# A change to a kernel

A Trainium2 kernel in Tile for eight cores. Each change is traced through the code before it is run; then its result is given, and at the end why.

## The inputs

From the reference program:

~~~python
kernel_name = 'mk_seq_postln_d1_jaxref_r4_d93ed7'
~~~

The reference program's inputs, by name, type and shape, before any split over the cores:

~~~text
L0_attn_x: bfloat16 [2, 2048, 256]
L0_attn_w_dw: bfloat16 [256, 3]
L0_attn_w_pw: bfloat16 [256, 256]
L0_attn_w_qkv: bfloat16 [768, 256]
L0_attn_w_o: bfloat16 [256, 256]
L0_attn_w_gate: bfloat16 [256, 256]
L0_attn_b_gate: bfloat16 [256]
L0_attn_ln_g: bfloat16 [256]
L0_attn_ln_b: bfloat16 [256]
L0_attn_w_moe_gate: bfloat16 [4, 256]
L0_attn_w1: bfloat16 [4, 1024, 256]
L0_attn_b1: bfloat16 [4, 1024]
L0_attn_w2: bfloat16 [4, 256, 1024]
L0_attn_b2: bfloat16 [4, 256]
L0_ffn_W_router: bfloat16 [256, 8]
L0_ffn_b_router: bfloat16 [8]
L0_ffn_W1: bfloat16 [8, 256, 1024]
L0_ffn_b1: bfloat16 [8, 1024]
L0_ffn_W2: bfloat16 [8, 1024, 256]
L0_ffn_b2: bfloat16 [8, 256]
~~~

## The kernel

This version passes the check below. Parts that the changes do not touch are left out, as marked.

~~~python
import numpy as np
import ml_dtypes
import concourse.bass as bass
from concourse import mybir
from concourse.libnrt import PhysicalAddress, logical_to_physical_core_id
from concourse.kernels.custom_comms.operand import get_peer_info
BF = mybir.dt.bfloat16
F32 = mybir.dt.float32
I32 = mybir.dt.int32
U32 = mybir.dt.uint32
ACT = mybir.ActivationFunctionType
ALU = mybir.AluOpType
AX = mybir.AxisListType
ENGT = mybir.EngineType
NOSYNC = mybir.DependencyInfo(mybir.DependencyClass.NoSync, mybir.DependencyReason.DATA)
ALL8 = [list(range(8))]
NPBF = ml_dtypes.bfloat16
T = 512
NB = 4
D = 256
HB = 2
HT = 256
def input_shard_spec():
    return {
        "L0_attn_w1": (("core_a", "core_b"), "hbm", None),
        "L0_attn_w2": (("core_a", "core_b"), None, "hbm"),
    }
def _tables():
    inv = 1.0 / 10000.0 ** (np.arange(0, 16, 2, dtype=np.float64) / 16)
    pos = np.arange(2048, dtype=np.float64)
    th = pos[None, :] * inv[:, None]
    d = np.arange(128)
    i = (d % 16) // 2
# ... lines 34 to 42 left out
    bd = bd.reshape(128, 136)
    causal = (np.arange(128)[:, None] <= np.arange(128)[None, :]).astype(np.float32)
    ident = np.eye(128)
    z = np.zeros((128, 128))
    rot = np.zeros((128, 128))
    for q in range(64):
        rot[2 * q + 1, 2 * q] = -1.0
        rot[2 * q, 2 * q + 1] = 1.0
    id2 = np.concatenate([ident, rot], axis=1)
    con1 = np.concatenate(
        [np.tile(causal, (1, 4)), np.tile((causal - 1) * 1e30, (1, 4)), bd, bd], axis=1
    )
    con2 = np.concatenate(
        [
            z, ident, z,
            np.triu(np.ones((128, 128)), 1),
            np.ones((128, 128)),
            np.arange(1, 257)[None, :].repeat(128, 0),
            np.stack([np.arange(1, 129), np.zeros(128)], 1)[:, None, :].repeat(8, 1).reshape(128, 16),
            np.stack([np.arange(129, 257), np.zeros(128)], 1)[:, None, :].repeat(8, 1).reshape(128, 16),
        ],
        axis=1,
    )
    even = ((d // 16) % 2 == 0).astype(np.float32)
    conf = np.concatenate([ident, np.arange(8)[None, :].repeat(128, 0)], axis=1).astype(np.float32)
    pc = np.zeros((8, 128, 12), np.float32)
    for p in range(8):
        pc[p, :, 0] = 0.0 if p % 4 == 0 else 1.0
        pc[p, :, 1] = 1.0 - pc[p, :, 0]
        pc[p, :, 2] = even
        pc[p, :, 3] = 1 - even
        for r in range(8):
            pc[p, :, 4 + r] = 1.0 if (r // 4 == p // 4 and r < p) else 0.0
    return cs.astype(NPBF), id2.astype(NPBF), con1.astype(NPBF), con2.astype(NPBF), conf, pc
def _peer(arm, q):
    ph = logical_to_physical_core_id(arm.logical - arm.logical % 8 + q, arm.node_id_4)
    return PhysicalAddress.from_phys(ph, node_id=arm.node_id_4)
def _engines(src, dst):
    return bin(get_peer_info(src, dst).peer_dma_mask).count("1")
def kernel(tc, ins, outs):
    from contextlib import ExitStack
    with ExitStack() as es:
        _body(tc, ins, outs, es)
def _body(tc, ins, outs, es):
    nc = tc.nc
    V, S, G, PE = nc.vector, nc.scalar, nc.gpsimd, nc.tensor
# ... lines 89 to 94 left out
    pc_d = nc.inline_tensor(pc_np.reshape(8 * 128, 12), name="pc_tab")
    cp = es.enter_context(tc.sbuf_pool(name="cp", bufs=1))
    wk = es.enter_context(tc.sbuf_pool(name="wk", bufs=2))
    ps = es.enter_context(tc.psum_pool(name="ps", bufs=1))
    def ct(shape, dt, name, tag=None):
        return cp.tile(shape, dt, name=name, tag=tag or name)
    def wt(shape, dt, name, tag=None, bufs=2):
        return wk.tile(shape, dt, name=name, tag=tag or name, bufs=bufs)
    def pmm(shape, dt=F32):
        return ps.tile(shape, dt, name="mm", tag="mm", bufs=3)
    def ptr(shape, dt=BF):
        return ps.tile(shape, dt, name="tr", tag="tr", bufs=3)
    def pacc(shape, dt=F32):
        return ps.tile(shape, dt, name="acc", tag="acc", bufs=1)
    def pfa(shape, dt=F32):
        return ps.tile(shape, dt, name="fa", tag="fa", bufs=1)
    def behind(m, first):
        tc.add_manual_dep(m.ins, first.ins.name, NOSYNC, reason="first write of the bank")
    pid = nc.sync.partition_id()
    x = ins["L0_attn_x"].rearrange("b t d -> (b t) d")
# ... lines 115 to 160 left out
    br_b = ct([128, 8], BF, "br_b")
    nc.sync.dma_start(out=br_b[:], in_=ins["L0_ffn_b_router"].rearrange("(a d) -> a d", a=1).to_broadcast([128, 8]))
    ident = idt[:, 0:128]
    rot = idt[:, 128:256]
    cmask = con1[:, 0:512]
    negm = con1[:, 512:1024]
    bd2 = con1[:, 1024:1296]
    ones_r0 = con1[:, 0:128]
    id0 = con2[:, 0:384]
    tri = con2[:, 384:512]
    ones128 = con2[:, 512:640]
    iota1 = con2[:, 640:896]
    tokc = con2[:, 896:928].rearrange("p (a e two) -> p a e two", a=2, two=2)
    identf = conf[:, 0:128]
# ... lines 175 to 185 left out
    for _ in range(10):
        PE.matmul(wu[:], zbf[:, 0:128], zbf[:], start=True, stop=True)
    wdf = ct([128, 2, 3], F32, "wdf")
    V.tensor_copy(wdf[:], wdw[:])
    wpd = ct([128, 3, 2, D], BF, "wpd")
    tp = ptr([128, 2, 2, 128])
    for k in range(2):
        for b in range(2):
            PE.transpose(tp[:, k, b, :], wpn[:, b, k * 128 : k * 128 + 128], ident)
    for k in range(2):
        for j in range(3):
            src = tp[:, k].rearrange("p b t -> p (b t)")
            if (k * 3 + j) % 2 == 0:
                V.tensor_scalar(wpd[:, j, k, :], src, wdf[:, k, j : j + 1], None, ALU.mult)
            else:
                S.activation(wpd[:, j, k, :], src, ACT.Copy, scale=wdf[:, k, j : j + 1])
    wqT = ct([128, 2, 768], BF, "wqT", "wqT")
    wrT = ct([128, 2, 512], BF, "wrT")
    def qkw(which):
        lo = which * 2
        for mat, dst, eng in ((ident, wqT, V.tensor_copy), (rot, wrT, S.copy)):
            if which == 2 and mat is rot:
                continue
            tp = ptr([128, 2, 2, 128], F32)
            for k in range(2):
                for b in range(2):
                    PE.matmul(tp[:, k, b, :], wqn[:, lo + b, k * 128 : k * 128 + 128], mat, start=True, stop=True)
            eng(dst[:, :, lo * 128 : lo * 128 + 256], tp[:].rearrange("p k b t -> p k (b t)"))
# ... lines 214 to 238 left out
    W8a = ct([128, 8, 1024], BF, "W8a")
    W8b = ct([128, 8, 1024], BF, "W8b")
    def share(i):
        tp = ptr([128, 1024])
        if i == 0:
            for k in range(2):
                for fb in range(4):
                    PE.transpose(tp[:, k * 512 + fb * 128 : k * 512 + fb * 128 + 128], w1s[:, fb, k * 128 : k * 128 + 128], ident)
        else:
            for fb in range(4):
                for k in range(2):
                    PE.transpose(tp[:, fb * 256 + k * 128 : fb * 256 + k * 128 + 128], w2s[:, k, fb * 128 : fb * 128 + 128], ident)
        V.tensor_copy(wsh[:, i, 0:512], tp[:, 0:512])
        S.copy(wsh[:, i, 512:1024], tp[:, 512:1024])
    def share_send(i):
        dst = (W8a, W8b)[i]
        with tc.collective(replica_groups=ALL8, shared_outs=[dst[:]], sems=1) as cc:
            inc = cc.remote_dma_broadcast_einops(dst[:], wsh[:, i, :], remote_sem=cc.sems[0], repeat="R p f -> S p R f")
            cc.wait_inc(cc.sems[0], inc, acquire=[dst[:]])
# ... lines 258 to 291 left out
        p_ = pacc([128, D])
# ... lines 293 to 302 left out
    def state(n):
        p_ = pacc([128, 2, 136])
        for c in range(2):
            for b in range(n):
                PE.matmul(p_[:, c, :], kt[:, b, c * 128 : c * 128 + 128], va[:, b, c * 8 : c * 8 + 8, :].rearrange("p h m -> p (h m)"), start=(b == 0), stop=(b == n - 1))
        return p_
    p_ = state(NB)
# ... lines 310 to 324 left out
        p_ = state(j + 1)
# ... lines 326 to 334 left out
    vc = ct([128, 128], F32, "vc")
# ... lines 336 to 340 left out
    wr = ct([128, 2, 8], F32, "wr")
    V.tensor_copy(wr[:], wr_b[:])
    br = ct([128, 8], F32, "br")
# ... lines 344 to 348 left out
        p_ = pmm([128, D])
# ... lines 350 to 354 left out
    hT = ct([128, 2, T], BF, "hT", "xT")
    gw = ct([128, NB, 4], F32, "gw")
    acc = ct([128, NB, D], F32, "acc")
    gwp = ct([128, NB, 128], BF, "gwp")
    G.memset(gwp[:].rearrange("p b e -> p (b e)"), 0.0)
    def rstd(mv, n):
        rs = wt([128, n], F32, "brs%d" % n)
        V.tensor_scalar(rs[:], mv, 1e-5, None, ALU.add)
        G.tensor_tensor(rs[:], rs[:], nhalf[:, 0:n], ALU.pow)
        return rs
    def stats(mv, src):
        st = wt([128, 6], F32, "bst")
        V.bn_stats(st[:], src)
        V.bn_aggr(mv, st[:])
    A = {}
    def blk(b):
        return slice(b * 128, b * 128 + 128)
# ... lines 372 to 394 left out
    for c in range(2):
        V.tensor_tensor(
            sp[:, c * 136 : c * 136 + 136].rearrange("p (h m) -> p h m", m=17),
            bd2[:, 0:136].rearrange("p (h m) -> p h m", m=17),
            pre[:, c * 17 : c * 17 + 17].unsqueeze(1).to_broadcast([128, 8, 17]),
            ALU.mult,
        )
    w1f = ct([128, 16, 1024], BF, "w1f")
    w2f = ct([128, 64, D], BF, "w2f")
    V.tensor_copy(w1f[0:1, :, 0], W8b[0:1, 7, 0:16])
    V.tensor_copy(w2f[0:1, 0:64:8, 0], W8b[0:1, 6, 0:8])
    for e in range(8):
        nc.sync.dma_start(out=w1f[:, e * 2 : e * 2 + 2, :], in_=ins["L0_ffn_W1"][e].rearrange("(k p) f -> p k f", p=128))
        nc.sync.dma_start(out=w2f[:, e * 8 : e * 8 + 8, :], in_=ins["L0_ffn_W2"][e].rearrange("(b p) d -> p b d", p=128))
    def values(b):
        bs = blk(b)
        sT = A["sT", b]
        av = (pacc if b % 2 == 0 else pfa)([128, 272])
        first = PE.matmul(av[:], ident, zbf[:, 0:272], start=True, stop=False, skip_group_check=True)
        if b > 0:
            for c in range(2):
                PE.matmul(av[:, c * 136 : c * 136 + 136], qT[:, c, bs], sl[:, b - 1, c * 136 : c * 136 + 136], start=False, stop=False, skip_group_check=True)
        for i in range(4):
            for c in range(2):
                for j in range(2):
                    h = c * 8 + i * 2 + j
                    PE.matmul(av[:, h * 17 : h * 17 + 17], sT[:, i, (c * 2 + j) * 128 : (c * 2 + j) * 128 + 128], va[:, b, h, :], start=False, stop=False, skip_group_check=True)
        for c in range(2):
            PE.matmul(av[:, c * 136 : c * 136 + 136], qT[:, c, bs], sp[:, c * 136 : c * 136 + 136], start=False, stop=(c == 1), skip_group_check=True)
        avv = av[:].rearrange("p (h m) -> p h m", m=17)
        rd = wt([128, 16], F32, "rd")
        V.tensor_scalar(rd[:], avv[:, :, 16], 1e-6, None, ALU.add)
        V.reciprocal(rd[:], rd[:])
        at = wt([128, 16, 16], BF, "at")
        V.tensor_tensor(at[:], avv[:, :, 0:16], rd[:].unsqueeze(2).to_broadcast([128, 16, 16]), ALU.mult)
        A["at", b] = at
    def output(b):
        at = A["at", b]
        tp = ptr([128, 2, 128])
        for k in range(2):
            PE.transpose(tp[:, k, :], at[:].rearrange("p h m -> p (h m)")[:, k * 128 : k * 128 + 128], ident)
        aT = wt([128, 2, 128], BF, "aT")
        S.copy(aT[:], tp[:])
        po = pmm([128, 2, D])
        for k in range(2):
            PE.matmul(po[:, 0, :], aT[:, k, :], woT[:, k, :], start=(k == 0), stop=(k == 1), skip_group_check=True)
        for k in range(2):
            PE.matmul(po[:, 1, k * 128 : k * 128 + 128], x1T[:, k, 1 + b * 128 : 129 + b * 128], ident, start=True, stop=True, skip_group_check=True)
        go = wt([128, D], F32, "go", "rpz")
        V.scalar_tensor_tensor(go[:], gate[:, b, :], 1.0, po[:, 0, :], ALU.add, ALU.mult)
        V.tensor_tensor(x2[:, b, :], go[:], po[:, 1, :], ALU.add)
        if b % 2 == 0:
            A["mv", b // 2] = wt([128, 2, 2], F32, "bmv")
        stats(A["mv", b // 2][:, b % 2, :], x2[:, b, :])
    def hidden(hf):
        mv = A["mv", hf]
        rs = rstd(mv[:, :, 1], 2)
        nb = wt([128, 2], F32, "nb")
        V.scalar_tensor_tensor(nb[:], mv[:, :, 0], -1.0, rs[:], ALU.mult, ALU.mult)
        for i in range(2):
            b = hf * HB + i
            bs = blk(b)
            xh = wt([128, D], BF, "xh")
            if i == 0:
                S.activation(xh[:], x2[:, b, :], ACT.Identity, bias=nb[:, i : i + 1], scale=rs[:, i : i + 1])
            else:
                V.tensor_scalar(xh[:], x2[:, b, :], rs[:, i : i + 1], nb[:, i : i + 1], ALU.mult, ALU.add)
            tp = ptr([128, 2, 128])
            for k in range(2):
                PE.transpose(tp[:, k, :], xh[:, k * 128 : k * 128 + 128], ident)
            V.tensor_scalar(hT[:, 0, bs], tp[:, 0, :], vc[:, 112:113], vc[:, 114:115], ALU.mult, ALU.add)
            S.activation(hT[:, 1, bs], tp[:, 1, :], ACT.Identity, bias=vc[:, 115:116], scale=vc[:, 113:114])
    def gating(hf):
        b0 = hf * HB
        bb = slice(b0, b0 + 2)
        lp = ptr([128, 2, 4], F32)
        for i in range(2):
            for k in range(2):
                PE.matmul(lp[:, i, :], hT[:, k, (b0 + i) * 128 : (b0 + i) * 128 + 128], wmg[:, k, :], start=(k == 0), stop=(k == 1))
        mx = wt([128, 2], F32, "mx")
        V.tensor_reduce(mx[:], lp[:], AX.X, ALU.max)
        lg = wt([128, 2, 4], F32, "lg")
        V.tensor_tensor(lg[:], lp[:], mx[:].unsqueeze(2).to_broadcast([128, 2, 4]), ALU.subtract)
        th = wt([128, 2, 4], F32, "th")
        S.activation(th[:], lg[:], ACT.Tanh, scale=0.5)
        de = wt([128, 2, 4], F32, "de")
        V.tensor_scalar(de[:], th[:], -1.0, 1.0, ALU.mult, ALU.add)
        V.reciprocal(de[:], de[:])
        ex = wt([128, 2, 4], F32, "ex")
        V.scalar_tensor_tensor(ex[:], th[:], 1.0, de[:], ALU.add, ALU.mult)
        sm = wt([128, 2], F32, "sm")
        V.tensor_reduce(sm[:], ex[:], AX.X, ALU.add)
        V.reciprocal(sm[:], sm[:])
        V.tensor_tensor(gw[:, bb, :], ex[:], sm[:].unsqueeze(2).to_broadcast([128, 2, 4]), ALU.mult)
        V.tensor_copy(gwp[:, bb, 0:4], gw[:, bb, :])
        tp = ptr([128, 2, 128])
        for i in range(2):
            PE.transpose(tp[:, i, :], gwp[:, b0 + i, :], ident)
        gT = wt([128, 2, 128], BF, "gT")
        S.copy(gT[:], tp[:])
        p_ = pmm([128, 2, D])
        for i in range(2):
            PE.matmul(p_[:, i, :], gT[:, i, :], b2a[:], start=True, stop=False)
            PE.matmul(p_[:, i, :], ident, x_tok[:, b0 + i, :], start=False, stop=True)
        for i in range(2):
            V.tensor_tensor(acc[:, b0 + i, :], p_[:, i, :], x2[:, b0 + i, :], ALU.add)
    hids = {}
    def moe1(hf, e):
        t0 = hf * HT
        hid = wt([128, 8, HT], BF, "hid", "st4", 4)
        for fp in range(4):
            p_ = pmm([128, 2, HT])
            for u in range(2):
                fb = fp * 2 + u
                R, fi = 2 * e + fb // 4, fb % 4
                for k in range(2):
                    PE.matmul(p_[:, u, :], W8a[:, R, k * 512 + fi * 128 : k * 512 + fi * 128 + 128], hT[:, k, t0 : t0 + HT], start=(k == 0), stop=(k == 1))
                S.activation(hid[:, fb, :], p_[:, u, :], ACT.Silu, bias=vc[:, e * 8 + fb : e * 8 + fb + 1])
        hids[hf, e] = hid
    def moe2(hf, e):
        hid = hids.pop((hf, e))
        y = pacc([128, 2, D])
        for i in range(2):
            b = hf * HB + i
            for fb in range(8):
                R, fi = 2 * e + fb // 4, fb % 4
                PE.matmul(y[:, i, :], hid[:, fb, i * 128 : i * 128 + 128], W8b[:, R, fi * 256 : fi * 256 + 256], start=(fb == 0), stop=(fb == 7))
            V.scalar_tensor_tensor(acc[:, b, :], y[:, i, :], gw[:, b, e : e + 1], acc[:, b, :], ALU.mult, ALU.add)
    x3 = ct([128, NB, D], F32, "x3", "kTm")
    x3b = ct([128, NB, D], BF, "x3b", "qT")
    wgt = ct([128, NB, 8], F32, "wgt")
    mine = ct([128, NB, D], BF, "mine", "kt")
    ENG = {"P": (PE, ENGT.PE), "A": (S, ENGT.Activation), "V": (V, ENGT.DVE)}
    yTs = ct([128, 3, 2, HT], BF, "yTs", "wqT")
    G.memset(yTs[:].rearrange("p i a b -> p (i a b)"), 0.0)
    TW = ct([128, 2, 2, 8, 2], BF, "TW")
    for hf in range(2):
        G.tensor_copy(TW[:, hf], tokc)
    regs = {}
    for key, (eng, _) in ENG.items():
# ... lines 535 to 538 left out
        st = eng.alloc_register("st" + key)
        eng.reg_mov(st, 256 if key == "A" else 128)
        regs[key] = (one, two, st)
    def normed(hf, dst):
        b0 = hf * HB
        mv = wt([128, 2, 2], F32, "bmv2")
        for i in range(2):
            stats(mv[:, i, :], acc[:, b0 + i, :])
        rs = rstd(mv[:, :, 1], 2)
        for i in range(2):
            V.tensor_scalar(dst[:, b0 + i, :], acc[:, b0 + i, :], mv[:, i, 0:1], rs[:, i : i + 1], ALU.subtract, ALU.mult)
    def route(hf):
        b0 = hf * HB
        normed(hf, x3)
        m8 = wt([128, 2, 8], F32, "m8")
        i8 = wt([128, 2, 8], U32, "i8")
        for i in range(2):
            b = b0 + i
            G.tensor_copy(x3b[:, b, :], x3[:, b, :])
            tpf = ptr([128, 2, 128], F32)
            for k in range(2):
                PE.transpose(tpf[:, k, :], x3[:, b, k * 128 : k * 128 + 128], identf)
            x3Tf = wt([128, 2, 128], F32, "x3Tf", "rpt")
            S.copy(x3Tf[:], tpf[:])
            lp = ptr([128, 8], F32)
            for k in range(2):
                PE.matmul(lp[:], x3Tf[:, k, :], wr[:, k, :], start=(k == 0), stop=(k == 1))
            lo = wt([128, 8], F32, "lo")
            V.tensor_tensor(lo[:], lp[:], br[:], ALU.add)
            V.max(m8[:, i, :], lo[:])
            V.max_index(i8[:, i, :], m8[:, i, :], lo[:])
        i8f = wt([128, 2, 2], F32, "i8f")
        V.tensor_copy(i8f[:], i8[:, :, 0:2])
        df = wt([128, 2], F32, "df")
        V.tensor_tensor(df[:], m8[:, :, 1], m8[:, :, 0], ALU.subtract)
        tt = wt([128, 2], F32, "tt")
        S.activation(tt[:], df[:], ACT.Tanh, scale=0.5)
        ww = wt([128, 2, 2], F32, "ww")
        V.tensor_scalar(ww[:, :, 1], tt[:], 0.5, 0.5, ALU.mult, ALU.add)
        V.tensor_scalar(ww[:, :, 0], tt[:], -0.5, 0.5, ALU.mult, ALU.add)
        wa = wt([128, 2, 2, 8], F32, "wa")
        for i in range(2):
            for j in range(2):
                V.tensor_scalar(wa[:, j, i, :], iota8, i8f[:, i, j : j + 1], ww[:, i, j : j + 1], ALU.is_equal, ALU.mult)
        V.tensor_tensor(wgt[:, b0 : b0 + 2, :], wa[:, 0], wa[:, 1], ALU.add)
        M = wt([128, 2, 8], BF, "M")
        V.tensor_scalar(M[:], wgt[:, b0 : b0 + 2, :], 0.0, None, ALU.is_gt)
        cn = ptr([128, 8], F32)
        for i in range(2):
            PE.matmul(cn[:], ones128, M[:, i, :], start=(i == 0), stop=(i == 1))
        rk = ptr([128, 2, 8], F32)
        PE.matmul(rk[:].rearrange("p a e -> p (a e)"), tri, M[:].rearrange("p a e -> p (a e)"), start=True, stop=False, skip_group_check=True)
        PE.matmul(rk[:, 1, :], ones128, M[:, 0, :], start=False, stop=True, skip_group_check=True)
        cnt = wt([1, 16], I32, "cnt")
        V.tensor_scalar(cnt[:, 0:8], cn[0:1, :], 1.0, None, ALU.max)
        ov = wt([1, 8], F32, "ov")
        V.tensor_scalar(ov[:], cn[0:1, :], 128.0, 127.0, ALU.is_gt, ALU.mult)
        V.tensor_scalar(cnt[:, 8:16], ov[:], 1.0, None, ALU.add)
        r1 = wt([128, 2, 8], F32, "r1")
        V.scalar_tensor_tensor(r1[:], rk[:], 1.0, M[:], ALU.add, ALU.mult)
        V.tensor_copy(TW[:, hf, :, :, 1], wgt[:, b0 : b0 + 2, :])
        sh = {}
        for key, (eng, et) in ENG.items():
            one, two, st = regs[key]
            _, v = nc.values_load_multi_w_load_instructions(cnt[0:1, 0:16], engines=(et,), min_val=1, max_val=256, skip_runtime_bounds_check_because="counts of 256 tokens, at least one")
            r0 = hf * 16
            for g in range(0, 8, 4):
                eng.move_shape([eng.shape_register(r0 + g + i) for i in range(4)], [[(one, v[g + i]), (one, one), (one, one), (one, one)] for i in range(4)])
                w = v[0:8] if key == "A" else v[8:16]
                eng.move_shape([eng.shape_register(r0 + 8 + g + i) for i in range(4)], [[(one, w[g + i]), (st, two), (one, one), (one, one)] for i in range(4)])
            sh[key] = [(eng.shape_register(r0 + e), eng.shape_register(r0 + 8 + e)) for e in range(8)]
        tw = wt([128, 2, 8, 2], F32, "tw")
        return {"r1": r1, "sh": sh, "tw": tw, "hf": hf}
    def gather(q, e):
        hf, sh, r1 = q["hf"], q["sh"], q["r1"]
        b0 = hf * HB
        P = wt([128, 2, HT], BF, "P", "rp0", 4)
        for tb in range(2):
            V.tensor_scalar(P[:, tb, :], iota1, r1[:, tb, e : e + 1], None, ALU.is_equal)
        xp = ptr([128, 2, HT], F32)
        for k in range(2):
            for tb in range(2):
                PE.matmul(xp[:, k, :].shape_from_register(sh["P"][e][0]), x3b[:, b0 + tb, k * 128 : k * 128 + 128], P[:, tb, :].shape_from_register(sh["P"][e][0]), start=(tb == 0), stop=(tb == 1))
        xe = wt([128, 2, HT], BF, "xe", "rp1", 3)
        S.activation(xe[:].shape_from_register(sh["A"][e][1]), xp[:].shape_from_register(sh["A"][e][1]), ACT.Copy)
        twp = ptr([128, 2, 2], F32)
        for sb in range(2):
            for tb in range(2):
                PE.matmul(twp[:, sb, :], P[:, tb, sb * 128 : sb * 128 + 128], TW[:, hf, tb, e, :], start=(tb == 0), stop=(tb == 1))
        V.tensor_copy(q["tw"][:, :, e, :], twp[:])
        q["xe", e] = xe
    def up(q, e):
        hf, sh, tw, xe = q["hf"], q["sh"], q["tw"], q["xe", e]
        n1 = {k: sh[k][e][0] for k in sh}
        hid = wt([128, 8, HT], BF, "hid", "st4", 4)
        for fp in range(4):
            p_ = pmm([128, 2, HT])
            for u in range(2):
                fb = fp * 2 + u
                for k in range(2):
                    PE.matmul(p_[:, u, :].shape_from_register(n1["P"]), w1f[:, e * 2 + k, fb * 128 : fb * 128 + 128], xe[:, k, :].shape_from_register(n1["P"]), start=(k == 0), stop=(k == 1))
                bias = vc[:, 32 + e * 8 + fb : 33 + e * 8 + fb]
                if u == 0:
                    S.activation(hid[:, fb, :].shape_from_register(n1["A"]), p_[:, u, :].shape_from_register(n1["A"]), ACT.Relu, bias=bias)
                else:
                    V.tensor_scalar(hid[:, fb, :].shape_from_register(n1["V"]), p_[:, u, :].shape_from_register(n1["V"]), bias, 0.0, ALU.add, ALU.max)
        PT = wt([128, HT], BF, "PT", None, 4)
        V.tensor_scalar(PT[:], iota1, tw[:, 0, e, 0:1], tw[:, 0, e, 1:2], ALU.is_equal, ALU.mult)
        PT2 = wt([128, HT], BF, "PT2", None, 4)
        G.tensor_scalar(PT2[:], iota1, tw[:, 1, e, 0:1], tw[:, 1, e, 1:2], ALU.is_equal, ALU.mult)
        q["up", e] = (hid, PT, PT2)
    def down(q, e):
        sh = q["sh"]
        hid = q["up", e][0]
        n1 = {k: sh[k][e][0] for k in sh}
        yT = yTs[:, e % 3]
        yp = pacc([128, 2, HT])
        for k in range(2):
            for fb in range(8):
                PE.matmul(yp[:, k, :].shape_from_register(n1["P"]), w2f[:, e * 8 + fb, k * 128 : k * 128 + 128], hid[:, fb, :].shape_from_register(n1["P"]), start=(fb == 0), stop=(fb == 7))
            bias = vc[:, 96 + e * 2 + k : 97 + e * 2 + k]
            if k == 0:
                S.activation(yT[:, k, :].shape_from_register(n1["A"]), yp[:, k, :].shape_from_register(n1["A"]), ACT.Identity, bias=bias)
            else:
                V.tensor_scalar(yT[:, k, :].shape_from_register(n1["V"]), yp[:, k, :].shape_from_register(n1["V"]), bias, None, ALU.add)
    def comb(q, e):
        sh = q["sh"]
        n2 = {k: sh[k][e][1] for k in sh}
        _, PT, PT2 = q["up", e]
        yT = yTs[:, e % 3]
        if e == 0:
            q["fa"] = pfa([128, 2, D])
            PE.matmul(q["fa"][:].rearrange("p a d -> p (a d)"), zbf[:, 0:128], zbf[:], start=True, stop=False, skip_group_check=True)
        fa = q["fa"]
        ys = ptr([128, 2, 2, 128], F32)
        for k in range(2):
            PE.matmul(ys[:, 0, k, :], yT[:, k, 0:128], ident, start=True, stop=True)
        for k in range(2):
            PE.matmul(ys[:, 1].shape_from_register(n2["P"]), yT[:, k, 128:256], id0[:, 128 - 128 * k : 384 - 128 * k].rearrange("p (a s) -> p a s", a=2).shape_from_register(n2["P"]), start=(k == 0), stop=(k == 1))
        yb = wt([128, 2, 2, 128], BF, "yb", "rpm")
        S.copy(yb[:, 0], ys[:, 0])
        V.tensor_copy(yb[:, 1].shape_from_register(n2["V"]), ys[:, 1].shape_from_register(n2["V"]))
        for tb in range(2):
            PE.matmul(fa[:, tb, :], PT[:, tb * 128 : tb * 128 + 128], yb[:, 0].rearrange("p a s -> p (a s)"), start=False, stop=False, skip_group_check=True)
            PE.matmul(fa[:, tb, :].rearrange("p (a s) -> p a s", a=2).shape_from_register(n2["P"]), PT2[:, tb * 128 : tb * 128 + 128], yb[:, 1].shape_from_register(n2["P"]), start=False, stop=(e == 7), skip_group_check=True)
    allo = W8a[:].rearrange("p r (b d) -> p r b d", b=NB)
    orow = outs[0].rearrange("b (r c p) d -> p (b r) c d", r=4, c=NB, p=128)
    def finish(q):
        hf, fa = q["hf"], q["fa"]
        b0 = hf * HB
        bb = slice(b0, b0 + 2)
        for tb in range(2):
            V.tensor_tensor(acc[:, b0 + tb, :], fa[:, tb, :], x3[:, b0 + tb, :], ALU.add)
        normed(hf, mine)
        G.tensor_copy(allo[:, 0, bb], mine[:, bb])
        with tc.collective(replica_groups=ALL8, shared_outs=[allo[:, :, bb]], sems=1, alternate_barrier_sems=(hf == 1)) as cc:
            for arm in tc.SwitchCoreId([ENGT.Pool], n=256):
                r = arm.logical % 8
                if r != 0:
                    me = get_peer_info(arm.pa, _peer(arm, 0))
                    cc.remote_dma(allo[:, r, bb], mine[:, bb], remote_sem=cc.sems[0], pid=me.peer_pid, routing_id=me.peer_routing_id, dma_engine_mask=me.peer_dma_mask)
                else:
                    cc.wait_entry_barrier(synchronizes=[allo[:, :, bb]])
                    cc.wait_inc(cc.sems[0], sum(_engines(_peer(arm, q_), arm.pa) for q_ in range(1, 8)), acquire=[allo[:, :, bb]])
        for c in range(b0, b0 + 2):
            nc.sync.dma_start(out=orow[:, :, c, :], in_=allo[:, :, c])
    values(0)
    values(1)
    output(0)
    output(1)
    values(2)
    hidden(0)
    values(3)
    output(2)
    moe1(0, 0)
    output(3)
    gating(0)
    hidden(1)
    Q = {}
    stages = [lambda i: gather(Q[i // 8], i % 8), lambda i: up(Q[i // 8], i % 8), lambda i: down(Q[i // 8], i % 8), lambda i: comb(Q[i // 8], i % 8)]
    lag = [2, 1, 0, -1]
    def step(i):
        for f, d in zip(stages, lag):
            if 0 <= i + d < 16:
                f(i + d)
    for e in range(1, 4):
        moe1(0, e)
        if e == 1:
            gating(1)
        moe2(0, e - 1)
    moe1(1, 0)
    moe2(0, 3)
    Q[0] = route(0)
    moe1(1, 1)
    moe2(1, 0)
    step(-2)
    moe1(1, 2)
    moe2(1, 1)
    step(-1)
    moe1(1, 3)
    moe2(1, 2)
    step(0)
    moe2(1, 3)
    Q[1] = route(1)
    for i in range(1, 17):
        step(i)
        if i == 8:
            finish(Q[0])
    finish(Q[1])
~~~

## The check

Each version is built for the chip and then run in the instruction-level simulator with its race detector on. The run must end, and the outputs must be finite and agree with the reference within bounds. A version can fail by a data race, a semaphore race, a deadlock, NaN or inf, wrong values, a read of memory that it has not written, or a refusal by the build. The simulator fills memory that was never written with NaN and refuses most reads of bytes that still belong to an earlier tile. Tile gives a tile its slot at its first write; tiles of one tag take their slots in the order in which the code first writes them, while other ready work may be reordered; a deadlock over slots is found when the kernel is built. The race detector takes semaphore waits and drains, with what follows from them, as order. Queue order serves between TensorE's matmuls and transposes, except in the row-tile case below; on another engine it does not order a compute instruction's write after an earlier compute instruction's read, whatever the distance. It also counts as data races, when nothing orders them, two engines on one PSUM bank and 32-partition quadrant, reads included; two matmuls from different row tiles of one tiling mode into one bank and quadrant; and two Pool instructions in which different Q7 cores both read or both write the same 16 partitions, the cores being counted from each operand's start partition. A wait on an engine's compute instruction covers its earlier compute instructions. Most reads of SBUF or PSUM bytes last written under another tensor's name are refused, padding included.

## Change 1, to the kernel above

~~~diff
--- before.py
+++ after.py
@@ -103,9 +103,9 @@
     def pmm(shape, dt=F32):
         return ps.tile(shape, dt, name="mm", tag="mm", bufs=3)
     def ptr(shape, dt=BF):
-        return ps.tile(shape, dt, name="tr", tag="tr", bufs=3)
+        return ps.tile(shape, dt, name="tr", tag="tr", bufs=2)
     def pacc(shape, dt=F32):
-        return ps.tile(shape, dt, name="acc", tag="acc", bufs=1)
+        return ps.tile(shape, dt, name="acc", tag="acc", bufs=2)
     def pfa(shape, dt=F32):
         return ps.tile(shape, dt, name="fa", tag="fa", bufs=1)
     def behind(m, first):
@@ -498,27 +498,31 @@
             PE.matmul(p_[:, i, :], ident, x_tok[:, b0 + i, :], start=False, stop=True)
         for i in range(2):
             V.tensor_tensor(acc[:, b0 + i, :], p_[:, i, :], x2[:, b0 + i, :], ALU.add)
-    hids = {}
-    def moe1(hf, e):
+    H = {}
+    def moe_up(m, c):
+        hf, e = divmod(m, 4)
         t0 = hf * HT
-        hid = wt([128, 8, HT], BF, "hid", "st4", 4)
-        for fp in range(4):
-            p_ = pmm([128, 2, HT])
-            for u in range(2):
-                fb = fp * 2 + u
-                R, fi = 2 * e + fb // 4, fb % 4
-                for k in range(2):
-                    PE.matmul(p_[:, u, :], W8a[:, R, k * 512 + fi * 128 : k * 512 + fi * 128 + 128], hT[:, k, t0 : t0 + HT], start=(k == 0), stop=(k == 1))
-                S.activation(hid[:, fb, :], p_[:, u, :], ACT.Silu, bias=vc[:, e * 8 + fb : e * 8 + fb + 1])
-        hids[hf, e] = hid
-    def moe2(hf, e):
-        hid = hids.pop((hf, e))
-        y = pacc([128, 2, D])
-        for i in range(2):
-            b = hf * HB + i
-            for fb in range(8):
-                R, fi = 2 * e + fb // 4, fb % 4
-                PE.matmul(y[:, i, :], hid[:, fb, i * 128 : i * 128 + 128], W8b[:, R, fi * 256 : fi * 256 + 256], start=(fb == 0), stop=(fb == 7))
+        if c == 0:
+            H[m] = wt([128, 8, HT], BF, "hid", "st4", 4)
+        hid = H[m]
+        p_ = pmm([128, 2, HT])
+        for u in range(2):
+            fb = c * 2 + u
+            R, fi = 2 * e + fb // 4, fb % 4
+            for k in range(2):
+                PE.matmul(p_[:, u, :], W8a[:, R, k * 512 + fi * 128 : k * 512 + fi * 128 + 128], hT[:, k, t0 : t0 + HT], start=(k == 0), stop=(k == 1))
+            S.activation(hid[:, fb, :], p_[:, u, :], ACT.Silu, bias=vc[:, e * 8 + fb : e * 8 + fb + 1])
+    def moe_down(m, c):
+        hf, e = divmod(m, 4)
+        if c == 0:
+            H["y", m] = pacc([128, 2, D])
+        hid, y = H[m], H["y", m]
+        i = c // 2
+        b = hf * HB + i
+        for fb in range(c % 2 * 4, c % 2 * 4 + 4):
+            R, fi = 2 * e + fb // 4, fb % 4
+            PE.matmul(y[:, i, :], hid[:, fb, i * 128 : i * 128 + 128], W8b[:, R, fi * 256 : fi * 256 + 256], start=(fb == 0), stop=(fb == 7))
+        if c % 2 == 1:
             V.scalar_tensor_tensor(acc[:, b, :], y[:, i, :], gw[:, b, e : e + 1], acc[:, b, :], ALU.mult, ALU.add)
     x3 = ct([128, NB, D], F32, "x3", "kTm")
     x3b = ct([128, NB, D], BF, "x3b", "qT")
@@ -544,35 +548,47 @@
         mv = wt([128, 2, 2], F32, "bmv2")
         for i in range(2):
             stats(mv[:, i, :], acc[:, b0 + i, :])
+            yield
         rs = rstd(mv[:, :, 1], 2)
+        yield
+        yield
         for i in range(2):
             V.tensor_scalar(dst[:, b0 + i, :], acc[:, b0 + i, :], mv[:, i, 0:1], rs[:, i : i + 1], ALU.subtract, ALU.mult)
-    def route(hf):
+        yield
+    def route(hf, q):
         b0 = hf * HB
-        normed(hf, x3)
+        yield from normed(hf, x3)
         m8 = wt([128, 2, 8], F32, "m8")
         i8 = wt([128, 2, 8], U32, "i8")
+        x3Tf = wt([128, 2, 2, 128], F32, "x3Tf", "rpt", 1)
         for i in range(2):
             b = b0 + i
             G.tensor_copy(x3b[:, b, :], x3[:, b, :])
             tpf = ptr([128, 2, 128], F32)
             for k in range(2):
                 PE.transpose(tpf[:, k, :], x3[:, b, k * 128 : k * 128 + 128], identf)
-            x3Tf = wt([128, 2, 128], F32, "x3Tf", "rpt")
-            S.copy(x3Tf[:], tpf[:])
-            lp = ptr([128, 8], F32)
-            for k in range(2):
-                PE.matmul(lp[:], x3Tf[:, k, :], wr[:, k, :], start=(k == 0), stop=(k == 1))
-            lo = wt([128, 8], F32, "lo")
-            V.tensor_tensor(lo[:], lp[:], br[:], ALU.add)
-            V.max(m8[:, i, :], lo[:])
-            V.max_index(i8[:, i, :], m8[:, i, :], lo[:])
+            yield
+            S.copy(x3Tf[:, i], tpf[:])
+        lp = ptr([128, 2, 8], F32)
+        for i in range(2):
+            yield
+            for k in range(2):
+                PE.matmul(lp[:, i, :], x3Tf[:, i, k, :], wr[:, k, :], start=(k == 0), stop=(k == 1))
+        yield
+        lo = wt([128, 2, 8], F32, "lo")
+        V.tensor_tensor(lo[:], lp[:], br[:].unsqueeze(1).to_broadcast([128, 2, 8]), ALU.add)
+        for i in range(2):
+            V.max(m8[:, i, :], lo[:, i, :])
+        df = wt([128, 2], F32, "df")
+        V.tensor_tensor(df[:], m8[:, :, 1], m8[:, :, 0], ALU.subtract)
+        for i in range(2):
+            V.max_index(i8[:, i, :], m8[:, i, :], lo[:, i, :])
         i8f = wt([128, 2, 2], F32, "i8f")
         V.tensor_copy(i8f[:], i8[:, :, 0:2])
-        df = wt([128, 2], F32, "df")
-        V.tensor_tensor(df[:], m8[:, :, 1], m8[:, :, 0], ALU.subtract)
+        yield
         tt = wt([128, 2], F32, "tt")
         S.activation(tt[:], df[:], ACT.Tanh, scale=0.5)
+        yield
         ww = wt([128, 2, 2], F32, "ww")
         V.tensor_scalar(ww[:, :, 1], tt[:], 0.5, 0.5, ALU.mult, ALU.add)
         V.tensor_scalar(ww[:, :, 0], tt[:], -0.5, 0.5, ALU.mult, ALU.add)
@@ -583,20 +599,25 @@
         V.tensor_tensor(wgt[:, b0 : b0 + 2, :], wa[:, 0], wa[:, 1], ALU.add)
         M = wt([128, 2, 8], BF, "M")
         V.tensor_scalar(M[:], wgt[:, b0 : b0 + 2, :], 0.0, None, ALU.is_gt)
-        cn = ptr([128, 8], F32)
-        for i in range(2):
-            PE.matmul(cn[:], ones128, M[:, i, :], start=(i == 0), stop=(i == 1))
-        rk = ptr([128, 2, 8], F32)
-        PE.matmul(rk[:].rearrange("p a e -> p (a e)"), tri, M[:].rearrange("p a e -> p (a e)"), start=True, stop=False, skip_group_check=True)
-        PE.matmul(rk[:, 1, :], ones128, M[:, 0, :], start=False, stop=True, skip_group_check=True)
+        V.tensor_copy(TW[:, hf, :, :, 1], wgt[:, b0 : b0 + 2, :])
+        yield
+        yield
+        cr = ptr([128, 3, 8], F32)
+        first = PE.matmul(cr[:, 0:2, :].rearrange("p a e -> p (a e)"), tri, M[:].rearrange("p a e -> p (a e)"), start=True, stop=False, skip_group_check=True)
+        behind(PE.matmul(cr[:, 1, :], ones128, M[:, 0, :], start=False, stop=False, skip_group_check=True), first)
+        for i in range(2):
+            behind(PE.matmul(cr[:, 2, :], ones128, M[:, i, :], start=False, stop=(i == 1), skip_group_check=True), first)
+        yield
         cnt = wt([1, 16], I32, "cnt")
-        V.tensor_scalar(cnt[:, 0:8], cn[0:1, :], 1.0, None, ALU.max)
+        V.tensor_scalar(cnt[:, 0:8], cr[0:1, 2, :], 1.0, None, ALU.max)
         ov = wt([1, 8], F32, "ov")
-        V.tensor_scalar(ov[:], cn[0:1, :], 128.0, 127.0, ALU.is_gt, ALU.mult)
+        V.tensor_scalar(ov[:], cr[0:1, 2, :], 128.0, 127.0, ALU.is_gt, ALU.mult)
         V.tensor_scalar(cnt[:, 8:16], ov[:], 1.0, None, ALU.add)
         r1 = wt([128, 2, 8], F32, "r1")
-        V.scalar_tensor_tensor(r1[:], rk[:], 1.0, M[:], ALU.add, ALU.mult)
-        V.tensor_copy(TW[:, hf, :, :, 1], wgt[:, b0 : b0 + 2, :])
+        V.scalar_tensor_tensor(r1[:], cr[:, 0:2, :], 1.0, M[:], ALU.add, ALU.mult)
+        q["r1"] = r1
+        yield
+        yield
         sh = {}
         for key, (eng, et) in ENG.items():
             one, two, st = regs[key]
@@ -607,89 +628,122 @@
                 w = v[0:8] if key == "A" else v[8:16]
                 eng.move_shape([eng.shape_register(r0 + 8 + g + i) for i in range(4)], [[(one, w[g + i]), (st, two), (one, one), (one, one)] for i in range(4)])
             sh[key] = [(eng.shape_register(r0 + e), eng.shape_register(r0 + 8 + e)) for e in range(8)]
-        tw = wt([128, 2, 8, 2], F32, "tw")
-        return {"r1": r1, "sh": sh, "tw": tw, "hf": hf}
-    def gather(q, e):
-        hf, sh, r1 = q["hf"], q["sh"], q["r1"]
-        b0 = hf * HB
+        q.update(sh=sh, hf=hf)
+        yield
+    def onehot(i):
+        q, e = Q[i // 8], i % 8
         P = wt([128, 2, HT], BF, "P", "rp0", 4)
         for tb in range(2):
-            V.tensor_scalar(P[:, tb, :], iota1, r1[:, tb, e : e + 1], None, ALU.is_equal)
+            V.tensor_scalar(P[:, tb, :], iota1, q["r1"][:, tb, e : e + 1], None, ALU.is_equal)
+        q["P", e] = P
+    def gather_x(i):
+        q, e = Q[i // 8], i % 8
+        n1 = q["sh"]["P"][e][0]
+        b0, P = q["hf"] * HB, q["P", e]
         xp = ptr([128, 2, HT], F32)
         for k in range(2):
             for tb in range(2):
-                PE.matmul(xp[:, k, :].shape_from_register(sh["P"][e][0]), x3b[:, b0 + tb, k * 128 : k * 128 + 128], P[:, tb, :].shape_from_register(sh["P"][e][0]), start=(tb == 0), stop=(tb == 1))
+                PE.matmul(xp[:, k, :].shape_from_register(n1), x3b[:, b0 + tb, k * 128 : k * 128 + 128], P[:, tb, :].shape_from_register(n1), start=(tb == 0), stop=(tb == 1))
         xe = wt([128, 2, HT], BF, "xe", "rp1", 3)
-        S.activation(xe[:].shape_from_register(sh["A"][e][1]), xp[:].shape_from_register(sh["A"][e][1]), ACT.Copy)
+        n2 = q["sh"]["A"][e][1]
+        S.activation(xe[:].shape_from_register(n2), xp[:].shape_from_register(n2), ACT.Copy)
+        q["xe", e] = xe
+    def gather_t(i):
+        q, e = Q[i // 8], i % 8
+        P = q["P", e]
         twp = ptr([128, 2, 2], F32)
         for sb in range(2):
             for tb in range(2):
-                PE.matmul(twp[:, sb, :], P[:, tb, sb * 128 : sb * 128 + 128], TW[:, hf, tb, e, :], start=(tb == 0), stop=(tb == 1))
-        V.tensor_copy(q["tw"][:, :, e, :], twp[:])
-        q["xe", e] = xe
-    def up(q, e):
-        hf, sh, tw, xe = q["hf"], q["sh"], q["tw"], q["xe", e]
+                PE.matmul(twp[:, sb, :], P[:, tb, sb * 128 : sb * 128 + 128], TW[:, q["hf"], tb, e, :], start=(tb == 0), stop=(tb == 1))
+        tw = wt([128, 2, 2], F32, "tw", None, 3)
+        q["tw", e] = (tw, twp)
+    def scatter(i):
+        q, e = Q[i // 8], i % 8
+        tw, twp = q["tw", e]
+        V.tensor_copy(tw[:], twp[:])
+        PT = wt([128, HT], BF, "PT", None, 4)
+        V.tensor_scalar(PT[:], iota1, tw[:, 0, 0:1], tw[:, 0, 1:2], ALU.is_equal, ALU.mult)
+        PT2 = wt([128, HT], BF, "PT2", None, 4)
+        G.tensor_scalar(PT2[:], iota1, tw[:, 1, 0:1], tw[:, 1, 1:2], ALU.is_equal, ALU.mult)
+        q["PT", e] = (PT, PT2)
+    def up(i, c):
+        q, e = Q[i // 8], i % 8
+        sh = q["sh"]
+        xe = q["xe", e]
         n1 = {k: sh[k][e][0] for k in sh}
-        hid = wt([128, 8, HT], BF, "hid", "st4", 4)
-        for fp in range(4):
-            p_ = pmm([128, 2, HT])
-            for u in range(2):
-                fb = fp * 2 + u
-                for k in range(2):
-                    PE.matmul(p_[:, u, :].shape_from_register(n1["P"]), w1f[:, e * 2 + k, fb * 128 : fb * 128 + 128], xe[:, k, :].shape_from_register(n1["P"]), start=(k == 0), stop=(k == 1))
-                bias = vc[:, 32 + e * 8 + fb : 33 + e * 8 + fb]
-                if u == 0:
-                    S.activation(hid[:, fb, :].shape_from_register(n1["A"]), p_[:, u, :].shape_from_register(n1["A"]), ACT.Relu, bias=bias)
-                else:
-                    V.tensor_scalar(hid[:, fb, :].shape_from_register(n1["V"]), p_[:, u, :].shape_from_register(n1["V"]), bias, 0.0, ALU.add, ALU.max)
-        PT = wt([128, HT], BF, "PT", None, 4)
-        V.tensor_scalar(PT[:], iota1, tw[:, 0, e, 0:1], tw[:, 0, e, 1:2], ALU.is_equal, ALU.mult)
-        PT2 = wt([128, HT], BF, "PT2", None, 4)
-        G.tensor_scalar(PT2[:], iota1, tw[:, 1, e, 0:1], tw[:, 1, e, 1:2], ALU.is_equal, ALU.mult)
-        q["up", e] = (hid, PT, PT2)
-    def down(q, e):
+        if c == 0:
+            q["hid", e] = wt([128, 8, HT], BF, "hid", "st4", 4)
+        hid = q["hid", e]
+        p_ = pmm([128, 2, HT])
+        for u in range(2):
+            fb = c * 2 + u
+            for k in range(2):
+                PE.matmul(p_[:, u, :].shape_from_register(n1["P"]), w1f[:, e * 2 + k, fb * 128 : fb * 128 + 128], xe[:, k, :].shape_from_register(n1["P"]), start=(k == 0), stop=(k == 1))
+            bias = vc[:, 32 + e * 8 + fb : 33 + e * 8 + fb]
+            if u == 0:
+                S.activation(hid[:, fb, :].shape_from_register(n1["A"]), p_[:, u, :].shape_from_register(n1["A"]), ACT.Relu, bias=bias)
+            else:
+                V.tensor_scalar(hid[:, fb, :].shape_from_register(n1["V"]), p_[:, u, :].shape_from_register(n1["V"]), bias, 0.0, ALU.add, ALU.max)
+    def down(i, c):
+        q, e = Q[i // 8], i % 8
         sh = q["sh"]
-        hid = q["up", e][0]
+        hid = q["hid", e]
         n1 = {k: sh[k][e][0] for k in sh}
         yT = yTs[:, e % 3]
-        yp = pacc([128, 2, HT])
-        for k in range(2):
-            for fb in range(8):
-                PE.matmul(yp[:, k, :].shape_from_register(n1["P"]), w2f[:, e * 8 + fb, k * 128 : k * 128 + 128], hid[:, fb, :].shape_from_register(n1["P"]), start=(fb == 0), stop=(fb == 7))
+        if c == 0:
+            q["yp", e] = pacc([128, 2, HT])
+        yp = q["yp", e]
+        k = c // 2
+        for fb in range(c % 2 * 4, c % 2 * 4 + 4):
+            PE.matmul(yp[:, k, :].shape_from_register(n1["P"]), w2f[:, e * 8 + fb, k * 128 : k * 128 + 128], hid[:, fb, :].shape_from_register(n1["P"]), start=(fb == 0), stop=(fb == 7))
+        if c % 2 == 1:
             bias = vc[:, 96 + e * 2 + k : 97 + e * 2 + k]
             if k == 0:
                 S.activation(yT[:, k, :].shape_from_register(n1["A"]), yp[:, k, :].shape_from_register(n1["A"]), ACT.Identity, bias=bias)
             else:
                 V.tensor_scalar(yT[:, k, :].shape_from_register(n1["V"]), yp[:, k, :].shape_from_register(n1["V"]), bias, None, ALU.add)
-    def comb(q, e):
-        sh = q["sh"]
-        n2 = {k: sh[k][e][1] for k in sh}
-        _, PT, PT2 = q["up", e]
+    def turn(i):
+        q, e = Q[i // 8], i % 8
+        n2 = q["sh"]["P"][e][1]
         yT = yTs[:, e % 3]
+        ys = ptr([128, 2, 2, 128], F32)
+        for k in range(2):
+            PE.matmul(ys[:, 0, k, :], yT[:, k, 0:128], ident, start=True, stop=True)
+        for k in range(2):
+            PE.matmul(ys[:, 1].shape_from_register(n2), yT[:, k, 128:256], id0[:, 128 - 128 * k : 384 - 128 * k].rearrange("p (a s) -> p a s", a=2).shape_from_register(n2), start=(k == 0), stop=(k == 1))
+        q["ys", e] = ys
+    def turned(i):
+        q, e = Q[i // 8], i % 8
+        n2 = q["sh"]["V"][e][1]
+        ys = q["ys", e]
+        yb = wt([128, 2, 2, 128], BF, "yb", "rpm", 2)
+        S.copy(yb[:, 0], ys[:, 0])
+        V.tensor_copy(yb[:, 1].shape_from_register(n2), ys[:, 1].shape_from_register(n2))
+        q["yb", e] = yb
+    def comb(i):
+        q, e = Q[i // 8], i % 8
+        n2 = q["sh"]["P"][e][1]
+        PT, PT2 = q["PT", e]
+        yb = q["yb", e]
         if e == 0:
             q["fa"] = pfa([128, 2, D])
             PE.matmul(q["fa"][:].rearrange("p a d -> p (a d)"), zbf[:, 0:128], zbf[:], start=True, stop=False, skip_group_check=True)
         fa = q["fa"]
-        ys = ptr([128, 2, 2, 128], F32)
-        for k in range(2):
-            PE.matmul(ys[:, 0, k, :], yT[:, k, 0:128], ident, start=True, stop=True)
-        for k in range(2):
-            PE.matmul(ys[:, 1].shape_from_register(n2["P"]), yT[:, k, 128:256], id0[:, 128 - 128 * k : 384 - 128 * k].rearrange("p (a s) -> p a s", a=2).shape_from_register(n2["P"]), start=(k == 0), stop=(k == 1))
-        yb = wt([128, 2, 2, 128], BF, "yb", "rpm")
-        S.copy(yb[:, 0], ys[:, 0])
-        V.tensor_copy(yb[:, 1].shape_from_register(n2["V"]), ys[:, 1].shape_from_register(n2["V"]))
         for tb in range(2):
             PE.matmul(fa[:, tb, :], PT[:, tb * 128 : tb * 128 + 128], yb[:, 0].rearrange("p a s -> p (a s)"), start=False, stop=False, skip_group_check=True)
-            PE.matmul(fa[:, tb, :].rearrange("p (a s) -> p a s", a=2).shape_from_register(n2["P"]), PT2[:, tb * 128 : tb * 128 + 128], yb[:, 1].shape_from_register(n2["P"]), start=False, stop=(e == 7), skip_group_check=True)
+            PE.matmul(fa[:, tb, :].rearrange("p (a s) -> p a s", a=2).shape_from_register(n2), PT2[:, tb * 128 : tb * 128 + 128], yb[:, 1].shape_from_register(n2), start=False, stop=(e == 7), skip_group_check=True)
     allo = W8a[:].rearrange("p r (b d) -> p r b d", b=NB)
     orow = outs[0].rearrange("b (r c p) d -> p (b r) c d", r=4, c=NB, p=128)
     def finish(q):
         hf, fa = q["hf"], q["fa"]
         b0 = hf * HB
-        bb = slice(b0, b0 + 2)
         for tb in range(2):
             V.tensor_tensor(acc[:, b0 + tb, :], fa[:, tb, :], x3[:, b0 + tb, :], ALU.add)
-        normed(hf, mine)
+            yield
+        yield from normed(hf, mine)
+    def deliver(hf):
+        b0 = hf * HB
+        bb = slice(b0, b0 + 2)
         G.tensor_copy(allo[:, 0, bb], mine[:, bb])
         with tc.collective(replica_groups=ALL8, shared_outs=[allo[:, :, bb]], sems=1, alternate_barrier_sems=(hf == 1)) as cc:
             for arm in tc.SwitchCoreId([ENGT.Pool], n=256):
@@ -710,38 +764,53 @@
     hidden(0)
     values(3)
     output(2)
-    moe1(0, 0)
     output(3)
     gating(0)
     hidden(1)
-    Q = {}
-    stages = [lambda i: gather(Q[i // 8], i % 8), lambda i: up(Q[i // 8], i % 8), lambda i: down(Q[i // 8], i % 8), lambda i: comb(Q[i // 8], i % 8)]
-    lag = [2, 1, 0, -1]
-    def step(i):
-        for f, d in zip(stages, lag):
-            if 0 <= i + d < 16:
-                f(i + d)
-    for e in range(1, 4):
-        moe1(0, e)
-        if e == 1:
-            gating(1)
-        moe2(0, e - 1)
-    moe1(1, 0)
-    moe2(0, 3)
-    Q[0] = route(0)
-    moe1(1, 1)
-    moe2(1, 0)
-    step(-2)
-    moe1(1, 2)
-    moe2(1, 1)
-    step(-1)
-    moe1(1, 3)
-    moe2(1, 2)
-    step(0)
-    moe2(1, 3)
-    Q[1] = route(1)
-    for i in range(1, 17):
-        step(i)
-        if i == 8:
-            finish(Q[0])
-    finish(Q[1])
+    gating(1)
+    Q = {0: {}, 1: {}}
+    side = []
+    def slot(n=1):
+        for _ in range(n):
+            if side and next(side[0], side) is side:
+                side.pop(0)
+    def drain():
+        while side:
+            slot()
+    def at(f, i, *a):
+        if 0 <= i < 16:
+            f(i, *a)
+    with tc.manual_schedule(engines={ENGT.PE, ENGT.Activation, ENGT.DVE}):
+        for m in range(-1, 8):
+            if m == 4:
+                side.append(route(0, Q[0]))
+            for c in range(4):
+                if m + 1 < 8:
+                    moe_up(m + 1, c)
+                if m >= 0:
+                    moe_down(m, c)
+                slot(2)
+        drain()
+        side.append(route(1, Q[1]))
+        onehot(0)
+        onehot(1)
+        for i in range(-3, 19):
+            at(scatter, i + 1)
+            at(turned, i - 2)
+            if i >= -2:
+                at(onehot, i + 4)
+            for c in range(4):
+                at(up, i + 1, c)
+                at(down, i, c)
+                slot()
+            at(gather_x, i + 3)
+            at(gather_t, i + 3)
+            at(comb, i - 3)
+            at(turn, i - 1)
+            slot()
+            if i == 10:
+                side.append(finish(Q[0]))
+        side.append(finish(Q[1]))
+        drain()
+    deliver(0)
+    deliver(1)
~~~

### Trace

1. The hunks, in diff order.
 - `ptr` goes from 3 to 2 bufs and `pacc` from 1 to 2.
 - `moe1`/`moe2` become `moe_up`/`moe_down` in chunks (tags st4, mm, acc).
 - `normed`, `route` and `finish` become generators; `x3Tf` becomes one tile of `rpt`, `lp` and `lo` cover both blocks, and `cn`/`rk` merge into `cr`.
 - `gather` splits into `onehot`, `gather_x`, `gather_t`, `scatter`; `tw` becomes a tile per expert with 3 bufs; `PT` and `PT2` keep 4 bufs but move to `scatter`.
 - `up` and `down` are chunked; `comb` splits into `turn`, `turned`, `comb`.
 - The collective moves to `deliver`, run last.
 - The driver becomes a software pipeline inside `tc.manual_schedule(engines={ENGT.PE, ENGT.Activation, ENGT.DVE})`.

2. PSUM space. Tags mm 3, tr 2, acc 2, fa 1 make 8 banks, the 8 that the Trainium skill's PSUM page gives. Before: 3+3+1+1 = 8. The largest tiles, such as `[128, 2, HT]` F32, are 2048 bytes, one bank. It fits.

3. `cr`. The first matmul (start) writes columns 0..15 and clears the bank's bits. `cr[:, 1, :]` then adds onto set bits. `cr[:, 2, :]` first overwrites (bits clear), then adds. Could the later ones precede the clearing? `behind(..., first)` orders each after it. The readers take `cr[0:1, 2, :]` and `cr[:, 0:2, :]`, all written. In `lp`, the second start clears bits only after group 0 is finished, and data stay. Values hold.

4. Generators. `slot` pops when `next(side[0], side)` returns the default. Route takes 19 calls: `tpf` 0 in call 6, `tpf` 1 in 7, `lp` matmuls in 9 and 10, `lo` in 11, `cr` in 15, `r1` in 16, `sh` in 18. For half 0 it starts at m=4 with 8 calls per m, and `drain()` finishes it; its `acc` was completed by `moe_down(3, 3)`. For half 1 it starts at i=-3 with 5 calls per trip, so call 18 falls in trip 0. First uses are `onehot(8)` at i=4 and `gather_x(8)` at i=5. No name is read early.

5. `fa` (1 buf). `comb(7)` runs at i=10, then `finish(Q[0])` is appended; its two reads of `fa` are in the first two slots of trip 11. `comb(8)`, which takes the new `fa`, is at the end of trip 11. The release comes first in every queue's order.

6. Tag tr with 2 slots (A, B). Question: does `twp`, written in trip j-3 by `gather_t(j)` and read in trip j-1 by `scatter(j)`, starve other tiles?
 - Trip -3: xp0 in A, released by its copy; twp0 in B.
 - Trip -2: tpf0, tpf1, then lp in A. xp1 must wait for B, freed by `scatter(0)`, which DVE reaches in trip -1 with nothing of PE's later work ahead of it. twp1 in B.
 - Trip -1: `lo` frees A; xp2, twp2 in A. cr waits for `scatter(1)` at the start of trip 0, B.
 - Trip 1: xp4, twp4 in A after `scatter(2)`; ys0 waits for twp3's B, freed by the copy in `scatter(3)`, first on DVE in trip 2.
 - Trip 2: after `turned(0)`, xp5 and twp5 in B; ys1 waits for twp4's A, freed by the first line of `scatter(4)`.
 PE waits on DVE work one trip ahead, but no cycle appears so far, provided DVE can reach those copies.

7. Tag PT with 4 slots. `PT = wt([128, HT], BF, "PT", None, 4)` is written by `V.tensor_scalar(PT[:], ...)` in `scatter(j)`. With `at(scatter, i + 1)` that is the start of trip j-1. Its reader is `comb(j)`, and `at(comb, i - 3)` puts that at the end of trip j+3. During trip i the live ones are j = i-3 .. i+1, five tiles on four slots. Can the fifth write wait harmlessly?
 - Trips -1, 0, 1, 2: PT0, PT1, PT2, PT3 take all four slots. No comb has run (`comb(0)` is at i=3).
 - Trip 3: `scatter(4)` copies twp4, then must write PT4. A slot needs PT0 released, so `comb(0)`'s PE matmuls must have been done.

8. Does PE reach `comb(0)` in trip 3 while DVE stands at PT4? PE order in trip 3: `up(4, 0)`, `down(3, 0)`, ..., `up(4, 3)`, `down(3, 3)`, `gather_x(6)`, `gather_t(6)`, `comb(0)`. Each `up` chunk takes `p_ = pmm([128, 2, HT])`, tag mm, 3 bufs. For u=1 the reader is `V.tensor_scalar(hid[:, fb, :]..., p_[:, u, :]...)`, on DVE. Chunks 0, 1 and 2 can fill three slots; their u=0 reads are on ScalarE and proceed, but each u=1 read stands in DVE order behind `scatter(4)`. Chunk 3 needs a fourth mm slot, so PE stops at `up(4, 3)`. `comb(0)` is behind it on PE.
 The cycle: DVE at PT4 waits for `comb(0)`; `comb(0)` waits in PE order for `up(4, 3)`; that waits for DVE's read of `up(4, 0)`'s bank, after PT4 on DVE. 

9. Could reordering escape? All three engines concerned are named in the manual schedule, and the code order is what that block sets for them; the DVE reads cannot pass PT4, nor can comb pass up. Only Pool is outside, and it writes PT2, not PT. PT2 also has five live on four slots, but Pool waiting for `comb(0)` blocks none of the three engines there. In the old code PT was written in `up` and used by `comb` two steps later, so four slots were ample.

10. Remaining tags. rp0 (4): P is written in trip j-4 and read in j-3, two live. rp1 (3): xe from trip j-3 to j-1, at most three. st4 (4): two hid tiles live. acc (2): y(m) and yp one at a time. `tw` (3): read only in its own scatter by V and G; tw4 needs tw1, long read. yTs e%3: `down(i)` writes, `turn(i-1)` reads one trip later. yb (2): written in trip j+2, read in j+3. These hold.

11. `deliver(0)`, `deliver(1)` are called in that order, and only `deliver(1)` passes `alternate_barrier_sems` as true; `allo` overlays W8a, whose last readers are the `moe_up` matmuls. Nothing conflicts there.

12. Weighing. The only fault found is step 7's five live PT tiles on four slots, which closes a cycle through the mm banks at trip 3 on every run, before any output exists. Slots are settled at build, so the forecast is that the build finds the deadlock. The remaining doubt is whether the manual schedule holds DVE strictly to code order. Parts left out do not bear on this.

Verdict before the run: it deadlocks (chance of passing: 9 in 100).

### Result

The version was refused by the build.

~~~text
AssertionError: In a pool, same tags must have the same bufs, align_bytes and offset, but bufs 1 != 2 or align_bytes 32 != 32 or offset None != None for rpt
~~~

## Trying a fix

The message says that two tiles of tag `rpt` in one pool ask for 1 and 2 bufs. The 1 is the change's `wt([128, 2, 2, 128], F32, "x3Tf", "rpt", 1)`; the old `x3Tf` took the default 2 of `wt`. No other printed line names `rpt`, so the 2 likely comes from a left-out tile. The repair must give `x3Tf` 2 bufs; a tag of its own would give up the shared space. Other shared tags agree in print: `rpm` 2, `rp0` 4, `rp1` 3, `st4` 4. Behind this refusal stands the fault of steps 7 and 8: `scatter(4)` wants a fifth `PT` slot before `comb(0)` frees one. `PT` and `PT2`, each live over five indices, therefore get 5 bufs.

~~~diff
--- before.py
+++ after.py
@@ -561,5 +561,5 @@
         m8 = wt([128, 2, 8], F32, "m8")
         i8 = wt([128, 2, 8], U32, "i8")
-        x3Tf = wt([128, 2, 2, 128], F32, "x3Tf", "rpt", 1)
+        x3Tf = wt([128, 2, 2, 128], F32, "x3Tf", "rpt")
         for i in range(2):
             b = b0 + i
@@ -662,7 +662,7 @@
         tw, twp = q["tw", e]
         V.tensor_copy(tw[:], twp[:])
-        PT = wt([128, HT], BF, "PT", None, 4)
+        PT = wt([128, HT], BF, "PT", None, 5)
         V.tensor_scalar(PT[:], iota1, tw[:, 0, 0:1], tw[:, 0, 1:2], ALU.is_equal, ALU.mult)
-        PT2 = wt([128, HT], BF, "PT2", None, 4)
+        PT2 = wt([128, HT], BF, "PT2", None, 5)
         G.tensor_scalar(PT2[:], iota1, tw[:, 1, 0:1], tw[:, 1, 1:2], ALU.is_equal, ALU.mult)
         q["PT", e] = (PT, PT2)
~~~

All known `rpt` tiles now ask for 2 bufs. With five `PT` slots, `scatter(5)` in trip 4 needs `comb(0)` from the end of trip 3, which on PE precedes all of trip 4's work, so that cycle is gone. The `tr` waits resolve at the next trip's first DVE copies. SBUF grows by 1024 bytes for `PT` and `PT2`, and by at most 2048 over the old kernel for `rpt`. Left-out space use and the untested manual order are the remaining risks; a pass is likelier than not. Chance of passing: 71 in 100.

The patched version passed the check.

The pass shows that 2 bufs on `x3Tf` agrees with the other `rpt` tiles. The 2 in the message comes from a tile in a left-out part, since no other printed line names `rpt`, so the try rests there on a line that is not shown. The patch cures the refusal and gives up the single slot and 1024 bytes for `PT` and `PT2`. The try's "must give `x3Tf` 2 bufs" is too strong, because a tag of its own with 1 buf would also remove the mismatch. The 5-buf hunks had no run alone, so they are not proven needed. The patched version was not run on a chip.

## Why change 1 failed

`wt` passes its last argument on as `bufs`, and the build requires tiles of one tag in one pool to have the same bufs; the rule comes from the message. Before the change these lines were protected because `x3Tf` named no bufs and took the default in `def wt(shape, dt, name, tag=None, bufs=2)`.

On a chip. The build refuses this version, so no program exists and nothing reaches a chip.

The trace in hindsight. Step 10, "Remaining tags", lists rp0, rp1, st4, acc, tw, yTs and yb, but never `rpt`. Step 1 had noted "`x3Tf` becomes one tile of `rpt`" and dropped the new argument `1`. The trace never compared that `1` with the bufs of the tag's other tiles. Step 12's "Parts left out do not bear on this" is false: no other printed line of the failing version names `rpt`, so the other tile lies in a left-out part.

The tag `rpt` differs from the tile's own name, as in `"go", "rpz"`, a hint that it is shared.

The deadlock of steps 7 to 9 was never shown by a run, since the refusal comes first and the patched version has 5 slots for `PT` and `PT2`. With them the fifth write, in `scatter(4)`, needs no release, and the sixth, in trip 4, follows `comb(0)` of trip 3. So the suspected cycle is absent there, and the pass leaves open whether 4 would have failed. The slot letters of step 6 were not confirmed by any run either.

Step 4 is wrong that `drain()` finishes the route of half 0: by its own count of 19 calls at 8 per m from m=4, that route ends in m=6, which leaves the order of first uses as stated.

To carry over. When a change adds or alters a tile's bufs argument or its tag, compare its bufs with those of every other tile of that tag in the pool, counting defaults, and counting the tile's name as its tag where `wt` is given none. The build refuses a mismatch, and by its message the same holds for align_bytes and offset.
